# A change to a kernel

A Trainium2 kernel in raw Bass. Each change is traced through the code before it is run; then its result is given, and at the end why.

## The inputs

The reference program's inputs, by name, type and shape:

~~~text
x: float32 [6250, 128]
src: int32 [100000]
dst: int32 [100000]
edge_type_4: int32 [100000]
edge_type_64: int32 [100000]
edge_weight1: float32 [100000, 1]
L0_gnn_W1: float32 [4, 256, 128]
L0_gnn_b1: float32 [4, 128]
L0_gnn_W2: float32 [4, 128, 128]
L0_gnn_b2: float32 [4, 128]
L0_gnn_attn_w: float32 [4, 256]
L0_gnn_attn_b: float32 [4]
L0_gnn_w_ih: float32 [384, 128]
L0_gnn_w_hh: float32 [384, 128]
L0_gnn_b_ih: float32 [384]
L0_gnn_b_hh: float32 [384]
L0_gnn_ln_gamma: float32 [128]
L0_gnn_ln_beta: float32 [128]
L1_gnn_high_atts: float32 [1, 128]
L1_gnn_diff_atts: float32 [1, 128]
L2_gnn_weight: float32 [8, 128, 128]
L2_gnn_w_comp: float32 [64, 8]
L2_gnn_h_bias: float32 [128]
L2_gnn_loop_weight: float32 [128, 128]
L3_gnn_W1: float32 [128, 128]
L3_gnn_b1: float32 [128]
L3_gnn_W2: float32 [128, 128]
L3_gnn_b2: float32 [128]
L3_gnn_W3: float32 [128, 128]
L3_gnn_b3: float32 [128]
~~~

## The kernel

This version passes the check below. Parts that the changes do not touch are left out, as marked.

~~~python
import numpy as np
import concourse.bass as bass
from concourse import mybir
from contextlib import ExitStack
F32 = mybir.dt.float32
BF16 = mybir.dt.bfloat16
I32 = mybir.dt.int32
ALU = mybir.AluOpType
ACT = mybir.ActivationFunctionType
AX = mybir.AxisListType.X
ds = bass.ds
P = 128
N, E, H = 6250, 100000, 128
TYPES, RELS, BASES = 4, 64, 8
EPS = 1e-5
ALPHA = 0.5
LOWEST = -1e30
NW = -(-N // P) + 1
NP = NW * P
LASTW, LASTN = N // P, N % P
EC = -(-E // P)
LAST_EC = E - (P - 1) * EC
# ... lines 23 to 28 stand in the diff
GROUPS = TILES // G
TP = TILES + STEP
SLOTS = P * TILES
BUCKETS = TYPES * NW
REAL = TYPES * (NW - 1)
CHUNK = REAL // 2
VG = -(-(TILES + (TYPES - 1) * (NW - 1)) // G)
VT = VG * G
COLS = 4
KG = -(-EC // COLS)
BATCH = 4
PF, SF = 6, 2
F_SRC, F_SRCT, F_KEYB, F_KEY, F_REL, F_WEIGHT = range(6)
SW = H + 2
HW = H + 4
LAG0 = 3
REG_DVE, REG_PE, REG_SP = 32, 64, 96
def bcast_mid(ap, n):
    return ap.unsqueeze(1).to_broadcast([ap.shape[0], n, ap.shape[1]])
def bcast_last(ap, n):
    return ap.unsqueeze(2).to_broadcast([ap.shape[0], ap.shape[1], n])
class Scope:
    def __init__(self, nc, name):
        self.nc, self.name, self.ctx, self.work, self.sems = nc, name, ExitStack(), ExitStack(), []
    def __enter__(self):
        self.ctx.__enter__()
        return self
    def __exit__(self, *a):
        self.work.close()
        if self.sems and a[0] is None:
            with self.nc.Block() as block:
                @block.sync
                def _(sp):
                    for semaphore in self.sems:
                        sp.sem_clear(semaphore)
        return self.ctx.__exit__(*a)
    def sb(self, name, shape, dt=F32):
        return self.ctx.enter_context(self.nc.sbuf_tensor(f"{self.name}_{name}", shape, dt))
    def ps(self, name, shape, dt=F32):
        return self.ctx.enter_context(self.nc.psum_tensor(f"{self.name}_{name}", shape, dt))
    def sem(self, name):
        self.sems.append(self.ctx.enter_context(self.nc.semaphore(f"{self.name}_{name}")))
        return self.sems[-1]
    def block(self):
        return self.work.enter_context(self.nc.Block())
def chained(engine, semaphore):
    count = [0]
    def link(instruction):
        count[0] += 1
        instruction.then_inc(semaphore, 1)
        engine.wait_ge(semaphore, count[0])
    return link
def wait(engine, semaphore, value):
    if not isinstance(value, int) or value > 0:
        engine.wait_ge(semaphore, value)
def for_windows(engine, body):
    for z in range(2):
        body(z, z, True)
    with engine.Fori(1, NW // 2) as i:
        for z in range(2):
            body(2 * i + z, z, False)
def for_groups(engine, stages, ring=R, groups=GROUPS):
    lags = [lag for lag, _ in stages]
    iters = groups // ring
    def step(k, i, r):
        for lag, stage in stages:
            g = k - lag
            if not isinstance(g, int) or 0 <= g < groups:
                stage(g, (r - lag) % ring, i + (r - lag) // ring)
    for k in range(min(0, *lags, 0), ring):
        step(k, k // ring, k % ring)
    with engine.Fori(1, iters - 1) as i:
        for r in range(ring):
            step(ring * i + r, i, r)
    for k in range(ring * (iters - 1), groups + max(lags)):
        step(k, k // ring, k % ring)
def gather_groups(pool, ring, freed, gathered, parts):
    for g in range(GROUPS):
        slot = g % ring
# ... lines 108 to 116 stand in the diff
    def bring(w, z, first):
        wait(pool, q["turned"], w - 1)
        pool.sem_inc(q["turns"], 1)
        for whole, staged in parts:
            last = pool.tensor_copy(staged[:, z, :], flat(whole[:, ds(w, 1), :]))
        last.then_inc(q["brought"], 1)
    for_windows(pool, bring)
def for_steps(engine, stages):
    for_groups(engine, stages, 2, NW)
def norm_vector(v, link, q, X, Y, tmp, st, n, relu=True):
    link(v.tensor_reduce(st[:, 0, :], X[:, :, :], AX, ALU.add))
    link(v.tensor_scalar(st[:, 0, :], st[:, 0, :], 1.0 / H, None, ALU.mult))
    v.tensor_tensor(Y[:, :, :], X[:, :, :], bcast_last(st[:, 0, :], H), ALU.subtract).then_inc(q["centred"], 1)
    v.wait_ge(q["squared"], 2 * n + 1)
    link(v.tensor_reduce(st[:, 1, :], tmp[:, :, :], AX, ALU.add))
    v.tensor_scalar(st[:, 1, :], st[:, 1, :], 1.0 / H, EPS, ALU.mult, ALU.add).then_inc(q["centred"], 1)
    v.wait_ge(q["squared"], 2 * n + 2)
    link(v.reciprocal(st[:, 1, :], st[:, 2, :]))
    link(v.tensor_tensor(Y[:, :, :], Y[:, :, :], bcast_last(st[:, 1, :], H), ALU.mult))
    if relu:
        link(v.tensor_scalar(Y[:, :, :], Y[:, :, :], 0.0, None, ALU.max))
def norm_scalar(act, q, Y, tmp, st, n):
    act.wait_ge(q["centred"], 2 * n + 1)
    act.activation(tmp[:, :, :], Y[:, :, :], ACT.Square).then_inc(q["squared"], 1)
    act.wait_ge(q["centred"], 2 * n + 2)
    act.activation(st[:, 2, :], st[:, 1, :], ACT.Sqrt).then_inc(q["squared"], 1)
def load_nodes(sp, X, x, loaded):
    sp.dma_start(X[:, 0:LASTW, :], x[0:LASTW * P, :].rearrange("(w p) h -> p w h", p=P)).then_inc(loaded, 16)
    sp.dma_start(X[0:LASTN, LASTW, :], x[LASTW * P:N, :]).then_inc(loaded, 16)
class Ranking:
    def __init__(self, s, K, name, n, ring, bucket, slot, psum, total, moves, place):
        self.K, self.n, self.ring, self.bucket, self.slot, self.psum = K, n, ring, bucket, slot, psum
        self.total, self.moves = total, moves
        self.per = 512 // n if n > 128 else COLS
        self.next, self.part = place(n).bitcast(I32), place(n).bitcast(I32)
        self.pieces = place(n).bitcast(BF16).rearrange("p (z n) -> p z n", z=2)
        self.hot, self.used, self.summed, self.moved, self.based, self.ranked, self.picked = (
            s.sem(f"{name}_{x}") for x in ("hot", "used", "summed", "moved", "based", "ranked", "picked"))
    def columns(self, k):
        return range(COLS * k, min(COLS * (k + 1), EC))
    def hot_of(self, i, j, count=1):
        return self.ring[:, i % 4, j * self.n:(j + count) * self.n]
    def hots(self, v, i):
        wait(v, self.used, i - 3)
        wait(v, self.picked, i - KG - 3)
        for j, c in enumerate(self.columns(i % KG)):
            o = v.tensor_scalar(self.hot_of(i, j), self.K["iota_b"][:, 0:self.n], self.bucket[:, c:c + 1], None, ALU.is_equal)
        o.then_inc(self.hot, 1)
    def count_hots(self, v):
        for k in range(KG):
            self.hots(v, k)
        v.wait_ge(self.used, KG)
    def count(self, pe):
        for k in range(KG):
            pe.wait_ge(self.hot, k + 1)
            n = len(self.columns(k))
            for j in range(n):
                m = pe.matmul(self.total, self.K["ones_b"][:, :], self.hot_of(k, j), start=(k == 0 and j == 0), stop=(k == KG - 1 and j == n - 1))
            m.then_inc(self.used, 1)
    def rank(self, pe):
        def group_sum(k):
            pe.wait_ge(self.hot, KG + k + 1)
            wait(pe, self.moved, k - 1)
# ... lines 180 to 213 left out
    def pick(self, v, link, rows):
# ... lines 215 to 217 left out
        for k in range(KG):
# ... lines 219 to 228 left out
            if k % BATCH == BATCH - 1 or k == KG - 1:
                v.wait_ge(self.picked, k + 1)
                rows(COLS * (k // BATCH) * BATCH, min(COLS * (k + 1), EC))
def prologue(nc, A, D, K, region):
    with Scope(nc, "pro") as s:
# ... lines 234 to 239 left out
        src, dst, typ, rel = (view(EC).bitcast(I32) for _ in range(4))
        weight, bucket_d, slot_d = view(EC), view(EC), view(EC)
# ... lines 242 to 245 left out
        wini, keyi, keyi_s = (view(EC).bitcast(I32) for _ in range(3))
# ... lines 247 to 262 left out
        wa, wb = (after_norm(TYPES * SW).rearrange("p (t c) -> p t c", c=SW) for _ in range(2))
        bias = after_norm(TYPES * SW)[0:1, :].rearrange("p (t c) -> p t c", c=SW)
        after_norm(2 * TP - 3 * TYPES * SW)
        hot_s = after_norm(4 * COLS * NW // 2).bitcast(BF16).rearrange("p (z c) -> p z c", z=4)
        tcol_s, passed_s = (flat_x[0:NW, n * TP:(n + 1) * TP] for n in range(2))
        assert 2 * TP <= late[0]
        bucket_s, slot_s = after_norm(EC), after_norm(EC)
        oa = after_norm(2 * TYPES * SW).rearrange("p (z c) -> p z c", z=2)
        hs, hT = (after_norm(2 * P).rearrange("p (z c) -> p z c", z=2) for _ in range(2))
        payd = K["slots"][:, 0:EC, :]
        pays = K["pays"]
        row_d, row_s = s.sb("row_d", [P, EC], I32), K["row_s"]
        spare_d, spare = s.sb("spare_d", [P, SPARE]), s.sb("spare", [P, SPARE])
        rowi, tilei = s.sb("rowi", [P, COLS * BATCH], I32), s.sb("tilei", [P, COLS * BATCH], I32)
        rowf, tilef = s.sb("rowf", [P, COLS * BATCH]), s.sb("tilef", [P, COLS * BATCH])
        cols = s.sb("cols", [P, 8])
        nti, nt, end, off = s.sb("nti", [P, NW], I32), s.sb("nt", [P, NW]), s.sb("end", [P, NW]), s.sb("off", [P, NW])
        st = s.sb("st", [P, 3, NW])
        masks = s.sb("masks_f", [P, 4])
        K["masks"] = s.sb("masks", [P, 1], I32)
        K.update({n: s.sb(n, [P, P], BF16) for n in ("ones_b", "before_b", "rest_b")})
        bank = s.ps("bank", [P, 8, 512])
        names = ("memset", "iota", "made", "cleared", "loaded_d", "loaded_r", "patterned", "zeroed", "keys", "paid", "paid_s", "rows_d", "rows_s",
                 "dve", "pool", "cols", "passed", "table", "tabled", "ends", "x_cleared", "x_loaded", "centred", "squared", "normed",
                 "w_cleared", "w_loaded", "turned", "copied", "pa_done", "pb_done", "pa_out", "pb_out", "brought", "slots_in")
        q = {n: s.sem(n) for n in names}
        stored_a = [s.sem(f"stored_a{z}") for z in range(2)]
        D_ = Ranking(s, K, "d", BUCKETS, hot_d, bucket_d, slot_d, [[bank[:, 2 * z + h, :] for h in range(2)] for z in range(2)],
                     bank[:, 5, 0:BUCKETS], [bank[:, 4 + 2 * z, 0:BUCKETS] for z in range(2)], view)
        S_ = Ranking(s, K, "s", NW, hot_s, bucket_s, slot_s, [[bank[:, 4 + z, :]] for z in range(2)],
                     bank[:, 0, 0:NW], [bank[:, 1 + z, 0:NW] for z in range(2)], after_norm)
        X, hid = K["x"], K["h"]
        half = TYPES * SW // 2
        ptr, pa, pb = bank[:, 6:8, :], bank[:, 0:2, :], bank[:, 2:4, :]
        taba = D["tab_src"].rearrange("(w p t) c -> w p (t c)", p=P, t=TYPES)
        block = s.block()
        def edge_array(engine, t, a, semaphore):
            for p0, p1 in ((0, 112), (112, P - 1)):
                engine.dma_start(t[p0:p1, :], a[p0 * EC:p1 * EC].rearrange("(p c) -> p c", c=EC)).then_inc(semaphore, 16)
            engine.dma_start(t[P - 1:P, 0:LAST_EC], a[(P - 1) * EC:E].rearrange("(p c) -> p c", p=1)).then_inc(semaphore, 16)
        @block.sync
        def _(sp):
            sp.wait_ge(q["cleared"], 1)
            edge_array(sp, dst, A["dst"], q["loaded_d"])
            edge_array(sp, src, A["src"], q["loaded_r"])
            edge_array(sp, rel, A["edge_type_64"], q["loaded_r"])
            sp.wait_ge(q["patterned"], 1)
            sp.dma_start(D["slots_d"][0:SLOTS, :].rearrange("(p t) f -> p (t f)", t=TILES), zero).then_inc(q["zeroed"], 16)
            sp.wait_ge(q["patterned"], 2)
            sp.dma_start(D["slots_s"][0:SLOTS, :].rearrange("(p t) f -> p (t f)", t=TILES), zero_s).then_inc(q["zeroed"], 16)
            sp.wait_ge(q["x_cleared"], 1)
            load_nodes(sp, X, A["x"], q["x_loaded"])
            sp.wait_ge(q["w_cleared"], 1)
            for t in range(TYPES):
                sp.dma_start(wa[:, t, 0:H], A["L0_gnn_W1"][t, 0:H, :]).then_inc(q["w_loaded"], 16)
                sp.dma_start(wb[:, t, 0:H], A["L0_gnn_W1"][t, H:2 * H, :]).then_inc(q["w_loaded"], 16)
                sp.dma_start(wa[:, t, H:H + 1], A["L0_gnn_attn_w"][t, 0:H].rearrange("(p a) -> p a", a=1)).then_inc(q["w_loaded"], 16)
                sp.dma_start(wb[:, t, H:H + 1], A["L0_gnn_attn_w"][t, H:2 * H].rearrange("(p a) -> p a", a=1)).then_inc(q["w_loaded"], 16)
            sp.dma_start(bias[0:1, :, 0:H], A["L0_gnn_b1"].rearrange("(a t) h -> a t h", a=1)).then_inc(q["w_loaded"], 16)
            sp.dma_start(bias[0:1, :, H], A["L0_gnn_attn_b"].rearrange("(a t) -> a t", a=1), allow_slow_non_contiguous=True).then_inc(q["w_loaded"], 16)
            for w in range(NW):
                sp.wait_ge(q["pa_out"], w + 1)
                sp.dma_start(taba[w, :, :], oa[:, w % 2, :]).then_inc(stored_a[w % 2], 16)
            for z in range(2):
                sp.wait_ge(stored_a[z], 16 * (NW // 2))
            for z in range(2):
                sp.wait_ge(K["scattered"][z], 16 * (EC // 2))
            sp.dma_start(K["slots"][:, :, :], D["slots_d"][0:SLOTS, :].rearrange("(p t) f -> p t f", t=TILES)).then_inc(q["slots_in"], 16)
            sp.wait_ge(q["slots_in"], 16)
        @block.gpsimd
        def _(pool):
            link = chained(pool, q["pool"])
            pool.iota(K["iota"][:, :], [[1, K["iota"].shape[1]]], base=0, channel_multiplier=0,
                      allow_small_or_imprecise_dtypes=True).then_inc(q["iota"], 1)
            pool.iota(K["pid"][:, :], [[0, 1]], base=0, channel_multiplier=1,
                      allow_small_or_imprecise_dtypes=True).then_inc(q["iota"], 1)
            z = zero.rearrange("p (t f) -> p t f", f=PF)
            link(pool.memset(zero, 0.0))
            pool.memset(z[:, :, F_KEYB:F_KEY + 1], -1.0).then_inc(q["patterned"], 1)
            link(pool.memset(zero_s, 0.0))
            pool.memset(zero_s.rearrange("p (t f) -> p t f", f=SF)[:, :, 1:2], -1.0).then_inc(q["patterned"], 1)
            pool.iota(spare[:, :], [[P, SPARE]], base=SLOTS + P - 1, channel_multiplier=0,
                      allow_small_or_imprecise_dtypes=True).then_inc(q["iota"], 1)
            pool.iota(c3, [[TYPES - 1, NW], [1, TYPES]], base=1, channel_multiplier=0,
                      allow_small_or_imprecise_dtypes=True).then_inc(q["iota"], 1)
            pool.iota(tcol, [[1, VT]], base=0, channel_multiplier=0, allow_small_or_imprecise_dtypes=True).then_inc(q["iota"], 1)
            pool.iota(tlast, [[G, GROUPS]], base=G - 1, channel_multiplier=0,
                      allow_small_or_imprecise_dtypes=True).then_inc(q["iota"], 1)
            pool.wait_ge(q["zeroed"], 32)
            pool.wait_ge(q["paid"], 3)
# ... lines 353 to 358 stand in the diff
        def _(act):
            act.wait_ge(q["cleared"], 1)
            edge_array(act, typ, A["edge_type_4"], q["loaded_d"])
            edge_array(act, weight, A["edge_weight1"].rearrange("e a -> (e a)"), q["loaded_r"])
            act.wait_ge(q["loaded_r"], 16 * 9)
            act.activation(payd[:, :, F_SRC].bitcast(I32), src, ACT.Copy)
            act.activation(payd[:, :, F_REL], rel, ACT.Copy)
            act.activation(payd[:, :, F_WEIGHT], weight, ACT.Copy)
            act.wait_ge(q["keys"], 1)
            act.activation(payd[:, :, F_KEY], keyi, ACT.Copy).then_inc(q["paid"], 1)
            act.activation(pays[:, :, 0].bitcast(I32), dst, ACT.Copy)
            act.wait_ge(q["keys"], 2)
            act.activation(pays[:, :, 1], keyi_s, ACT.Copy).then_inc(q["paid_s"], 1)
            act.wait_ge(q["zeroed"], 32)
            norm_scalar(act, q, hid, tmp, st, 0)
            act.wait_ge(q["normed"], 1)
            def bring(w, z, turn):
                wait(act, q["turned"], w - 1)
                act.activation(hs[:, z, :], flat(hid[:, ds(w, 1), :]), ACT.Copy).then_inc(q["brought"], 1)
            def evacuate(w, z, turn):
                act.wait_ge(q["turned"], w + 1)
                wait(act, q["pb_done"], w - 1)
                act.activation(hT[:, z, :], ptr[:, z, 0:P], ACT.Copy).then_inc(q["copied"], 1)
                act.wait_ge(q["pa_done"], w + 1)
                if not isinstance(w, int) or w > 1:
                    act.wait_ge(stored_a[z], (w - z) * 8)
                act.activation(oa[:, z, :].rearrange("p (a c) -> p a c", a=2), pa[:, :, 0:half], ACT.Copy).then_inc(q["pa_out"], 1)
            for_steps(act, [(0, bring), (1, evacuate)])
        @block.vector
        def _(v):
            link = chained(v, q["dve"])
            for t, value in ((src, NP), (dst, NP), (typ, 0), (rel, 0)):
                v.memset(t[:, LAST_EC:EC], value)
            link(v.memset(weight[:, LAST_EC:EC], 0.0))
            v.nop().then_inc(q["cleared"], 1)
            v.memset(X[:, LASTW:NW, :], 0.0).then_inc(q["x_cleared"], 1)
            v.memset(K["ones"][:, :], 1.0)
            v.memset(K["ones_b"][:, :], 1.0)
            v.wait_ge(q["iota"], 2)
            link(v.tensor_scalar(K["ident"][:, :], K["iota"][:, 0:P], K["pid"][:, 0:1], None, ALU.is_equal))
            v.tensor_scalar(masks[:, 0:1], K["pid"][:, 0:1], 0.0, 63.0, ALU.is_equal, ALU.mult)
            v.tensor_scalar(masks[:, 1:2], K["pid"][:, 0:1], 1.0, 63.0 * 64, ALU.is_equal, ALU.mult)
            link(v.tensor_scalar(masks[:, 2:3], K["pid"][:, 0:1], 2.0, 63.0 * 64 * 64, ALU.is_equal, ALU.mult))
            link(v.tensor_reduce(masks[:, 3:4], masks[:, 0:3], AX, ALU.add))
            v.tensor_copy(K["masks"][:, :], masks[:, 3:4])
            v.tensor_copy(K["ident_b"][:, :], K["ident"][:, :])
            v.tensor_scalar(K["before_b"][:, :], K["iota"][:, 0:P], K["pid"][:, 0:1], None, ALU.is_gt)
            v.tensor_scalar(K["rest_b"][:, :], K["iota"][:, 0:P], K["pid"][:, 0:1], None, ALU.is_le)
            link(v.tensor_copy(K["iota_b"][:, :], K["iota"][:, 0:BUCKETS]))
            v.wait_ge(q["loaded_d"], 16 * 6)
            v.tensor_scalar(wini, dst, 7, None, ALU.logical_shift_right)
            link(v.tensor_scalar(keyi, dst, P - 1, None, ALU.bitwise_and))
            v.nop().then_inc(q["keys"], 1)
            link(v.scalar_tensor_tensor(bucket_d, wini, float(TYPES), typ, ALU.mult, ALU.add))
            D_.count_hots(v)
            v.wait_ge(q["iota"], 6)
            link(v.tensor_copy(total, D_.total))
            by_type = total.rearrange("p (w t) -> p w t", t=TYPES)
            link(v.tensor_reduce(ntd, by_type, AX, ALU.add))
            link(v.tensor_scalar(nti[:, :], ntd, float(P - 1), None, ALU.add))
            link(v.tensor_scalar(nti[:, :], nti[:, :], 7, None, ALU.logical_shift_right))
            link(v.tensor_scalar(ntd, nti[:, :], 1.0, None, ALU.max))
            link(v.tensor_tensor_scan(endd, ntd, K["ones"][:, 0:NW], 0.0, ALU.add, ALU.mult))
            link(v.tensor_tensor(offd, endd, ntd, ALU.subtract))
            starts = first.rearrange("p (w t) -> p w t", t=TYPES)
# ... lines 424 to 428 left out
            v.scalar_tensor_tensor(payd[:, :, F_SRCT].bitcast(I32), src, float(TYPES), typ, ALU.mult, ALU.add).then_inc(q["paid"], 1)
            v.scalar_tensor_tensor(payd[:, :, F_KEYB], bucket_d, float(P), keyi, ALU.mult, ALU.add).then_inc(q["paid"], 1)
            link(v.tensor_scalar(spare_d[:, :], wini[:, LAST_EC:EC], float(NW), None, ALU.is_equal))
            link(v.tensor_tensor(spare_d[:, :], spare_d[:, :], spare[:, :], ALU.mult))
            def rows_of(slot, row, done):
                def rows(c0, c1):
# ... lines 435 to 444 left out
                    v.scalar_tensor_tensor(row[:, c0:c1], rowf[:, 0:n], float(TILES), tilef[:, 0:n], ALU.mult, ALU.add).then_inc(done, 1)
# ... lines 446 to 484 left out
            v.tensor_scalar(pairs_of(REG_PE, 2 * G + 1)[:, :, 0:G], fours(inti, REG_PE), R0 * G - 1, None, ALU.bitwise_and)
# ... lines 486 to 566 left out
            for_windows(pe, products)
            pe.wait_ge(q["pa_out"], NW)
            pe.wait_ge(q["pb_out"], NW)
            S_.count(pe)
            S_.rank(pe)
            pe.wait_ge(q["ends"], 2)
            pe.matmul(bank[0:NW, 7, 0:1], end[0:1, :], K["ones"][0:1, 0:1], start=True, stop=True).then_inc(q["cols"], 1)
            pe.wait_ge(q["passed"], 2)
            for h in range(2):
                m = pe.matmul(bank[0:1, 6 + h, 0:TP // 2], K["ones"][0:NW, 0:1], passed_s[:, h * (TP // 2):(h + 1) * (TP // 2)], start=True, stop=True)
            m.then_inc(q["table"], 1)
def load_windows_of(nc, K, side, g, before=0):
    if isinstance(g, int):
        first = max(G * g - before, 0)
        at = slice(first, G * (g + 1))
    else:
        at = ds(g * G - before, G + before)
    _, windows = nc.values_load_multi_w_load_instructions(
        K["tile_win"][0:1, side, at], engines=[mybir.EngineType.DVE], min_val=0, max_val=NW - 1,
        skip_runtime_bounds_check_because="the chip clamps the windows to NW - 1 as it works them out")
    return [windows[0]] * (G + before - len(windows)) + list(windows)
def edges0(nc, A, D, K, region):
    with Scope(nc, "edge0") as s:
        place = K["x"][:, :, :].rearrange("p w h -> p (w h)")
        used = [0]
        def view(n):
            used[0] += n
            return place[:, used[0] - n:used[0]]
        rows = view(R0 * G * SW).rearrange("p (r c) -> p r c", c=SW)
        hotT = view(2 * G * P).rearrange("p (z n) -> p z n", z=2)
        hidden = view(2 * G * SW).rearrange("p (z g c) -> p z g c", z=2, g=G)
        assert used[0] <= NW * H
        hot = s.sb("hot", [P, 4, G, P])
        p_t = s.ps("p_t", [P, 2, 512])
        p_h = s.ps("p_h", [P, 2, 2, 512])
        p_a = s.ps("p_a", [P, 2, 512])
        q = {n: s.sem(n) for n in ("counted", "hot", "turned", "copied", "summed", "scored", "hidden", "product", "added",
                                   "tiles_in", "freed")}
        gathered = [K["pool_sems"].pop() for _ in range(R0)]
        block = s.block()
        slots, regs = K["slots"], K["regs"]
        sums, table = region[:, 0:BUCKETS, :], region[:, 1:BUCKETS + 1, :]
        two = G // 2
        def load_registers(engine, row, g, n, most, first=0, count=None):
            count = count or n
            at = slice(g * n + first, g * n + first + count) if isinstance(g, int) else ds(g * n + first, count)
            _, values = nc.values_load_multi_w_load_instructions(
                regs[row:row + 1, at], engines=[engine], min_val=0, max_val=most,
                skip_runtime_bounds_check_because="the chip bounds the tiles and buckets as it works them out")
            return list(values)
        @block.sync
        def _(sp):
            def tile_in(g, slot, turn):
                sp.wait_ge(gathered[slot], 16 * G * (turn + 1))
                sp.sem_inc(q["tiles_in"], 1)
            def tile_out(g, slot, turn):
                at = slice(g, g + 1) if isinstance(g, int) else ds(g, 1)
                pairs = sp.value_load(regs[REG_SP:REG_SP + 1, at], min_val=1, max_val=VG)
                sp.wait_ge(q["summed"], pairs)
                sp.sem_inc(q["freed"], 1)
            for_groups(sp, [(0, tile_in), (LAG0, tile_out)], R0)
        @block.gpsimd
        def _(pool):
# ... lines 630 to 635 stand in the diff
        def _(v):
            v.memset(hidden[:, :, :, H + 1:H + 2], 1.0).then_inc(q["counted"], 1)
            def hots(g, slot, turn):
                tiles = load_registers(mybir.EngineType.DVE, REG_DVE, g, 2 * G, TILES - 1, 0, G)
                wait(v, q["product"], g - 3)
                for j in range(G):
                    o = v.tensor_scalar(hot[:, slot, j, :], K["iota"][:, 0:P], slots[:, ds(tiles[j], 1), F_KEYB],
                                        K["negoff"][:, ds(G * g + j, 1)], ALU.subtract, ALU.is_equal)
                o.then_inc(q["hot"], 1)
            def accumulate(g, slot, turn):
                buckets = load_registers(mybir.EngineType.DVE, REG_DVE, g, 2 * G, BUCKETS - 1, G, G)
                v.wait_ge(q["product"], g + 1)
                for j in range(G):
                    at = flat(sums[:, ds(buckets[j], 1), :])
                    wait(v, q["added"], G * g + j)
                    v.scalar_tensor_tensor(at, at, K["keep"][:, ds(G * g + j, 1)], p_a[:, j // two, (j % two) * SW:(j % two + 1) * SW],
                                           ALU.mult, ALU.add).then_inc(q["added"], 1)
            for_groups(v, [(-1, hots), (3, accumulate)], 4, VG)
        @block.tensor
        def _(pe):
            def turn_hots(g, slot, turn):
                pe.wait_ge(q["hot"], g + 1)
                wait(pe, q["copied"], g - 1)
                for j in range(G):
                    m = pe.transpose(p_t[:, slot % 2, j * P:(j + 1) * P], hot[:, slot, j, :], K["ident"][:, :])
                m.then_inc(q["turned"], 1)
            def inputs(g, slot, turn):
                n = 2 * G + 1
                places = load_registers(mybir.EngineType.PE, REG_PE, g, n, R0 * G - 1, 0, G)
                buckets = load_registers(mybir.EngineType.PE, REG_PE, g, n, BUCKETS - 1, G, G)
                last = slice(g * n + 2 * G, (g + 1) * n) if isinstance(g, int) else ds(g * n + 2 * G, 1)
                groups = pe.value_load(regs[REG_PE:REG_PE + 1, last], min_val=1, max_val=GROUPS)
                pe.wait_ge(q["copied"], g + 1)
                wait(pe, q["hidden"], g - 1)
                pe.wait_ge(q["tiles_in"], groups)
                for j in range(G):
                    at = p_h[:, slot % 2, j // two, (j % two) * SW:(j % two) * SW + H + 1]
                    pe.matmul(at, K["ident"][:, :], flat(rows[:, ds(places[j], 1), 0:H + 1]), start=True, stop=False)
                    m = pe.matmul(at, hotT[:, slot % 2, j * P:(j + 1) * P], flat(table[:, ds(buckets[j], 1), 0:H + 1]), start=False, stop=True)
                m.then_inc(q["summed"], 1)
            def outputs(g, slot, turn):
                pe.wait_ge(q["hidden"], g + 1)
                wait(pe, q["added"], G * g)
                for j in range(G):
                    m = pe.matmul(p_a[:, j // two, (j % two) * SW:(j % two + 1) * SW], hot[:, slot, j, :], hidden[:, slot % 2, j, :], start=True, stop=True)
                m.then_inc(q["product"], 1)
            pe.wait_ge(q["counted"], 1)
            for_groups(pe, [(0, turn_hots), (2, outputs), (1, inputs)], 4, VG)
        @block.scalar
        def _(act):
            def copy_hots(g, slot, turn):
                act.wait_ge(q["turned"], g + 1)
                wait(act, q["summed"], g - 1)
                act.activation(hotT[:, slot % 2, :], p_t[:, slot % 2, :], ACT.Copy).then_inc(q["copied"], 1)
            def hide(g, slot, turn):
                z = slot % 2
                act.wait_ge(q["summed"], g + 1)
                wait(act, q["product"], g - 1)
                act.activation(hidden[:, z, :, H].rearrange("p (a b) -> p a b", a=2), p_h[:, z, :, :][:, :, H:H + SW + 1:SW],
                               ACT.Sigmoid).then_inc(q["scored"], 1)
                act.wait_ge(q["scored"], g + 1)
                for j in range(G):
                    a = act.activation(hidden[:, z, j, 0:H], p_h[:, z, j // two, (j % two) * SW:(j % two) * SW + H], ACT.Relu,
# ... lines 699 to 702 left out
def middle(nc, A, D, K, region):
# ... lines 704 to 706 left out
    with Scope(nc, "mid") as s:
        comp = s.sb("comp", [RELS, BASES])
        rel = s.sb("rel", [P, 2, G, 1], BF16)
        relhot = s.sb("relhot", [RELS, 2, G, P])
        coef = s.sb("coef", [P, 2, G, BASES])
        place = X[:, :, :].rearrange("p w h -> p (w h)")
        used = [0]
        def view(n, z=1, parts=P):
            used[0] += n
            assert used[0] <= NW * H
            at = place[0:parts, used[0] - n:used[0]]
            return at.rearrange("p (z c) -> p z c", z=z) if z > 1 else at
        w2 = view(TYPES * H, TYPES)
        b2 = view(H, parts=TYPES)
        wi, wh = view(3 * H), view(3 * H)
        bi, bh = view(3 * H, parts=1), view(3 * H, parts=1)
        sT = view(2 * TYPES * P, 2)
        hs, hT = view(2 * H, 2), view(2 * P, 2)
        accs = view(2 * TYPES * SW, 2)
        cT = view(2 * P, 2, TYPES)
        aT = view(2 * P, 2)
        rz = view(4 * H, 2)
        new = view(4 * H).rearrange("p (z a h) -> p z a h", z=2, a=2)
        st = s.sb("st", [P, 3, NW])
        gb = s.sb("gb", [P, 2, H])
        hd = s.sb("hd", [P, 2, H])
        tmp = flat_region[:, 0:NW * H].rearrange("p (w h) -> p w h", w=NW)
        rows = flat_region[:, NW * H:NW * (H + HW)].rearrange("p (w c) -> p w c", w=NW)
        p_s = s.ps("p_s", [P, 2, 512])
        p_h = s.ps("p_h", [P, 2, 512])
        p_a = s.ps("p_a", [P, 2, 512])
        p_g = s.ps("p_g", [P, 2, 512])
        p_r, p_c = p_s[0:RELS, :, :], p_g[:, :, 0:G * BASES]
        q = {n: s.sem(n) for n in ("comp_in", "rel_staged", "rel_row", "relhot_done", "coef_sum", "coef_done",
                                   "counted", "loaded", "turned", "s_copied", "h_copied", "agg", "agg_copied",
                                   "gates", "rz_done", "arg", "tanh_done", "step", "gru_done", "h_brought", "a_brought",
                                   "cleared", "x_loaded", "dve", "centred", "squared", "ready", "rows_tanh", "rows_done", "stored", "degree", "root")}
        coef_out = [s.sem(f"coef_out{z}") for z in range(2)]
        block = s.block()
        slots = K["slots"]
        LOADS = 1 + 1 + 4
        @block.sync
        def _(sp):
            sp.dma_start(comp[:, :], A["L2_gnn_w_comp"]).then_inc(q["comp_in"], 16)
            sp.dma_start(w2, A["L0_gnn_W2"].rearrange("t k h -> k t h")).then_inc(q["loaded"], 16)
            sp.dma_start(b2, A["L0_gnn_b2"]).then_inc(q["loaded"], 16)
            for t, n in ((wi, "w_ih_t"), (wh, "w_hh_t")):
                sp.dma_start(t[:, :], A[n]).then_inc(q["loaded"], 16)
            for t, n in ((bi, "L0_gnn_b_ih"), (bh, "L0_gnn_b_hh")):
                sp.dma_start(t[:, :], A[n].rearrange("(a n) -> a n", a=1)).then_inc(q["loaded"], 16)
            for j, n in enumerate(("L0_gnn_ln_gamma", "L0_gnn_ln_beta")):
                sp.dma_start(gb[:, j, :], A[n].rearrange("(a h) -> a h", a=1).to_broadcast([P, H])).then_inc(q["x_loaded"], 16)
            for j, n in enumerate(("L1_gnn_high_atts", "L1_gnn_diff_atts")):
                sp.dma_start(hd[:, j, :], A[n].to_broadcast([P, H])).then_inc(q["x_loaded"], 16)
            def store(g, slot, turn):
                sp.wait_ge(q["coef_done"], g + 1)
                sp.dma_start(D["coef"][:, ds(g * (G * BASES), G * BASES)],
                             coef[:, slot % 2, :, :].rearrange("p g b -> p (g b)")).then_inc(coef_out[slot % 2], 16)
            for_groups(sp, [(0, store)])
            for z in range(2):
                sp.wait_ge(coef_out[z], 8 * GROUPS)
            sp.wait_ge(q["cleared"], 1)
            load_nodes(sp, X, A["x"], q["x_loaded"])
            sp.wait_ge(q["rows_done"], 1)
            sp.dma_start(D["tab1"].rearrange("(w p) c -> p w c", p=P), rows).then_inc(q["stored"], 16)
            sp.wait_ge(q["stored"], 16)
            for z in range(2):
                sp.wait_ge(K["scattered"][2 + z], 16 * (EC // 2))
# ... lines 775 to 780 stand in the diff
        def _(pe):
            pe.wait_ge(q["comp_in"], 16)
            def relation_rows(g, slot, turn):
                pe.wait_ge(q["rel_staged"], g + 1)
                wait(pe, q["relhot_done"], g - 1)
                for j in range(G):
                    m = pe.matmul(p_r[:, slot % 2, j * P:(j + 1) * P], rel[:, slot % 2, j, :].to_broadcast([P, RELS]), K["ident_b"][:, :],
                                  start=True, stop=True)
                m.then_inc(q["rel_row"], 1)
            def relation_coefs(g, slot, turn):
                pe.wait_ge(q["relhot_done"], g + 1)
                wait(pe, q["coef_done"], g - 1)
                for j in range(G):
                    m = pe.matmul(p_c[:, slot % 2, j * BASES:(j + 1) * BASES], relhot[:, slot % 2, j, :], comp[:, :], start=True, stop=True)
                m.then_inc(q["coef_sum"], 1)
            for_groups(pe, [(0, relation_rows), (1, relation_coefs)])
            pe.wait_ge(q["loaded"], 16 * LOADS)
            def turn(w, z, _):
                wait(pe, q["s_copied"], w - 1)
                wait(pe, q["h_copied"], 2 * (w - 1))
                pe.wait_ge(q["h_brought"], w + 1)
                pe.wait_ge(q["a_brought"], w + 1)
                a = accs[:, z, :].rearrange("p (t c) -> p t c", c=SW)
                for t in range(TYPES):
                    pe.transpose(p_s[:, z, t * P:(t + 1) * P], a[:, t, 0:H], K["ident"][:, :])
                pe.transpose(p_h[:, z, 0:P], hs[:, z, :], K["ident"][:, :])
                pe.transpose(p_h[0:TYPES, z, P:2 * P], a[:, :, H], K["ident"][:, :]).then_inc(q["turned"], 1)
            def products(w, z, _):
                pe.wait_ge(q["s_copied"], w + 1)
                pe.wait_ge(q["h_copied"], 2 * (w + 1))
                wait(pe, q["agg_copied"], w - 1)
                for t in range(TYPES):
                    pe.matmul(p_a[:, z, 0:P], w2[:, t, :], sT[:, z, t * P:(t + 1) * P], start=(t == 0), stop=False)
                pe.matmul(p_a[:, z, 0:P], b2[:, :], cT[:, z, :], start=False, stop=True).then_inc(q["agg"], 1)
                pe.wait_ge(q["agg_copied"], w + 1)
                wait(pe, q["gru_done"], w - 1)
                g, one = p_g[:, z, :], K["ones"][0:1, :]
                pe.matmul(g[:, 0:2 * H], aT[:, z, :], wi[:, 0:2 * H], start=True, stop=False)
                pe.matmul(g[:, 0:2 * H], hT[:, z, :], wh[:, 0:2 * H], start=False, stop=False)
                pe.matmul(g[:, 0:2 * H], one, bi[:, 0:2 * H], start=False, stop=False)
                pe.matmul(g[:, 0:2 * H], one, bh[:, 0:2 * H], start=False, stop=True)
                pe.matmul(g[:, 2 * H:3 * H], aT[:, z, :], wi[:, 2 * H:3 * H], start=True, stop=False)
                pe.matmul(g[:, 2 * H:3 * H], one, bi[:, 2 * H:3 * H], start=False, stop=True)
                pe.matmul(g[:, 3 * H:4 * H], hT[:, z, :], wh[:, 2 * H:3 * H], start=True, stop=False)
                pe.matmul(g[:, 3 * H:4 * H], one, bh[:, 2 * H:3 * H], start=False, stop=True).then_inc(q["gates"], 1)
            for_steps(pe, [(0, turn), (1, products)])
        @block.scalar
        def _(act):
            def relations(g, slot, turn):
                wait(act, q["rel_row"], g - 1)
                act.activation(rel[:, slot % 2, :, :], slots[:, ds(g * G, G), F_REL:F_REL + 1], ACT.Copy).then_inc(q["rel_staged"], 1)
            for_groups(act, [(0, relations)])
            def bring(w, z, _):
                wait(act, q["turned"], w - 1)
                act.activation(hs[:, z, :], flat(hid[:, ds(w, 1), :]), ACT.Copy).then_inc(q["h_brought"], 1)
            def gates(w, z, _):
                act.wait_ge(q["turned"], w + 1)
                wait(act, q["agg"], w - 1)
                act.activation(sT[:, z, :], p_s[:, z, :], ACT.Copy).then_inc(q["s_copied"], 1)
                act.wait_ge(q["agg"], w + 1)
                wait(act, q["gates"], w - 1)
                act.activation(aT[:, z, :], p_a[:, z, 0:P], ACT.Copy).then_inc(q["agg_copied"], 1)
                act.wait_ge(q["gates"], w + 1)
                wait(act, q["gru_done"], w - 1)
                act.activation(rz[:, z, :], p_g[:, z, 0:2 * H], ACT.Sigmoid).then_inc(q["rz_done"], 1)
# ... lines 846 to 911 left out
def edges1(nc, D, K, acc):
    with Scope(nc, "edge1") as s:
# ... lines 914 to 933 left out
        gathered = [K["pool_sems"].pop() for _ in range(R1)]
# ... lines 935 to 939 left out
        def _(pool):
            pool.wait_ge(q["loaded"], 16)
            gather_groups(pool, R1, q["sums"], gathered, [(rows, D["tab1"], slots, 0)])
        @block.scalar
        def _(act):
            act.wait_ge(q["loaded"], 16)
            act.wait_ge(q["cleared"], 1)
            def scores(g, slot, turn):
                act.wait_ge(q["other_done"], g + 1)
                act.wait_ge(gathered[slot], 16 * G * (turn + 1))
# ... lines 950 to 1148 left out
def edges2(nc, D, K, acc):
# ... lines 1150 to 1153 left out
    with Scope(nc, "edge2") as s:
# ... lines 1155 to 1159 left out
        gathered = [K["pool_sems"].pop() for _ in range(R)]
# ... lines 1161 to 1166 left out
        def _(pool):
            gather_groups(pool, R, q["product"], gathered, [(rows, D["tab2"], slots, F_SRC)])
        @block.scalar
        def _(act):
            act.wait_ge(q["loaded"], 16)
            def scale(g, slot, turn):
                act.wait_ge(gathered[slot], 16 * G * (turn + 1))
# ... lines 1174 to 1180 left out
        def _(v):
# ... lines 1182 to 1186 left out
            def chain(g, slot, turn):
                sums = not isinstance(g, int) or g >= 2
                w = load_windows_of(nc, K, 0, g - 2) if sums else None
                v.wait_ge(gathered[slot], 16 * G * (turn + 1))
# ... lines 1191 to 1194 left out
                done = 0
                for b in range(2, VB):
                    for j in range(G):
                        if sums and (j == 0 or (b, j) == (VB - 1, G // 2)):
                            accumulate(g - 2, (slot - 2) % R, done, w)
                            done += 1
# ... lines 1201 to 1206 left out
                if sums:
                    for j in range(done, G):
# ... lines 1209 to 1249 left out
def table3(nc, A, D, K, layer, own):
    hid = K["h"]
    with Scope(nc, f"tab3_{layer}") as s:
# ... lines 1253 to 1260 left out
        def _(sp):
            sp.dma_start(wt[:, :], A[f"L3_gnn_W{layer}"]).then_inc(q["loaded"], 16)
            parts = 5
            n = NW // parts
            for j in range(parts):
                sp.wait_ge(q["out"], n * (j + 1))
                sp.dma_start(tab[:, n * j:n * (j + 1), :], own[:, n * j:n * (j + 1), :]).then_inc(q["stored"], 16)
            sp.wait_ge(q["stored"], 16 * parts)
# ... lines 1269 to 1296 left out
def edges3(nc, D, K, layer, acc):
    with Scope(nc, f"edge3_{layer}") as s:
# ... lines 1299 to 1302 left out
        gathered = [K["pool_sems"].pop() for _ in range(R3)]
# ... lines 1304 to 1306 left out
        def _(pool):
            gather_groups(pool, R3, q["product"], gathered, [(rows, D[f"tab3_{layer}"], slots, F_SRC)])
# ... lines 1309 to 1325 left out
        def _(pe):
            def products(g, slot, turn):
                pe.wait_ge(q["onehot_done"], g + 1)
                pe.wait_ge(gathered[slot], 16 * G * (turn + 1))
# ... lines 1330 to 1362 left out
def build(nc, A, out, stop=99):
# ... lines 1364 to 1372 left out
    with Scope(nc, "all") as s:
        K = {
# ... lines 1375 to 1379 left out
            "pool_sems": [s.ctx.enter_context(nc.semaphore(f"pool_dma{n}")) for n in range(R0 + R + 3 * R3 + R1)],
            "scattered": [s.ctx.enter_context(nc.semaphore(f"scattered{z}")) for z in range(4)],
# ... lines 1382 to 1385 left out
        with Scope(nc, "acc0") as a:
            K["pays"], K["row_s"] = a.sb("pays", [P, EC, SF]), a.sb("row_s", [P, EC], I32)
# ... lines 1388 to 1425 left out
~~~

## The check

Each version is built for the chip and then run in the instruction-level simulator with its race detector on. The run must end, and the outputs must be finite and agree with the reference within bounds. A version can fail by a data race, a semaphore race, a deadlock, NaN or inf, wrong values, a read of memory that it has not written, or a refusal by the build. The simulator fills memory that was never written with NaN and refuses most reads of bytes that still belong to an earlier tile. The race detector takes semaphore waits and drains, with what follows from them, as order. Queue order serves between TensorE's matmuls and transposes, except in the row-tile case below; on another engine it does not order a compute instruction's write after an earlier compute instruction's read, whatever the distance. It also counts as data races, when nothing orders them, two engines on one PSUM bank and 32-partition quadrant, reads included; two matmuls from different row tiles of one tiling mode into one bank and quadrant; and two Pool instructions in which different Q7 cores both read or both write the same 16 partitions, the cores being counted from each operand's start partition. A wait on an engine's compute instruction covers its earlier compute instructions. Most reads of SBUF or PSUM bytes last written under another tensor's name are refused, padding included.

## Change 1, to the kernel above

~~~diff
--- before.py
+++ after.py
@@ -23,6 +23,7 @@
 SPARE = EC - LAST_EC
 G, R, R1 = 4, 4, 8
 R3 = 8
+FLIGHT = 3
 R0 = 8
 STEP = 32
 TILES = -(-(-(-E // P) + NW) // STEP) * STEP
@@ -108,9 +109,16 @@
         wait(pool, freed, g - ring + 1)
         for j in range(G):
             for rows, table, slots, field in parts:
+                landed(pool, gathered, G * g + j - FLIGHT, ring)
                 index = slots[:, G * g + j, field:field + 1].bitcast(I32)
                 pool.indirect_dma_start(out=rows[:, slot, j, :], out_offset=None, in_=table[:, :],
                                         in_offset=bass.IndirectOffsetOnAxis(ap=index, axis=0)).then_inc(gathered[slot], 16)
+def landed(pool, gathered, tile, ring):
+    if tile >= 0:
+        pool.wait_ge(gathered[tile // G % ring], 16 * (G * (tile // G // ring) + tile % G + 1))
+def scattered(pool, semaphores, column):
+    if column >= 0:
+        pool.wait_ge(semaphores[column % 2], 16 * (column // 2 + 1))
 def flat(ap):
     return ap.rearrange("p a f -> p (a f)")
 def bring_windows(pool, q, parts):
@@ -353,6 +361,7 @@
             for c in range(EC):
                 if c % (COLS * BATCH) == 0:
                     pool.wait_ge(q["rows_d"], c // (COLS * BATCH) + 1)
+                scattered(pool, K["scattered"][0:2], c - FLIGHT)
                 pool.indirect_dma_start(out=D["slots_d"][:, :], out_offset=bass.IndirectOffsetOnAxis(ap=row_d[:, c:c + 1], axis=0),
                                         in_=payd[:, c, :], in_offset=None).then_inc(K["scattered"][c % 2], 16)
         @block.scalar
@@ -630,6 +639,7 @@
             for g in range(GROUPS):
                 wait(pool, q["freed"], g - R0 + 1)
                 for j in range(G):
+                    landed(pool, gathered, G * g + j - FLIGHT, R0)
                     pool.indirect_dma_start(out=rows[:, (g % R0) * G + j, :], out_offset=None, in_=D["tab_src"][:, :],
                                             in_offset=bass.IndirectOffsetOnAxis(ap=slots[:, G * g + j, F_SRCT:F_SRCT + 1].bitcast(I32), axis=0)).then_inc(gathered[g % R0], 16)
         @block.vector
@@ -775,6 +785,7 @@
         @block.gpsimd
         def _(pool):
             for c in range(EC):
+                scattered(pool, K["scattered"][2:4], c - FLIGHT)
                 pool.indirect_dma_start(out=D["slots_s"][:, :], out_offset=bass.IndirectOffsetOnAxis(ap=K["row_s"][:, c:c + 1], axis=0),
                                         in_=K["pays"][:, c, :], in_offset=None).then_inc(K["scattered"][2 + c % 2], 16)
         @block.tensor
~~~

### Trace

1. Hunks in order.
 - `FLIGHT = 3` is new.
 - `gather_groups` calls `landed(...)` before each gather. Two module helpers, `landed` and `scattered`, put Pool waits on `gathered[...]` and on a pair of `K["scattered"]`.
 - Prologue: a wait before each scatter to `slots_d`, on `K["scattered"][0:2]`.
 - `edges0`: a wait before each gather into `rows`, on the R0 = 8 `gathered` semaphores.
 - `middle`: a wait before each scatter to `slots_s`, on `K["scattered"][2:4]`.
 - No buffer, bank, tag or operand changes.

2. Constants. EC = ceil(100000/128) = 782 and NW = 49 + 1 = 50. TILES is 782 + 50 = 832, already a multiple of 32, so GROUPS = 208. `GROUPS`, `EC`, `c` and `g` are Python ints in these loops, so `tile >= 0` and `column >= 0` are decided while tracing. Both helpers are module functions called after definition; their textual place below `gather_groups` does no harm.

3. Can the new waits block for ever? Prologue, c = 3: `scattered(pool, ..., 0)` waits for `semaphores[0] >= 16`. Scatters 0 and 2 were already issued and each adds 16. Middle trip, c = 400: column 397, semaphore 1, value 16 * 199; the odd columns 1..397 number 199, all issued. Last, c = 781: column 778, semaphore 0, 16 * 390; the even columns 0..778 number 390. Every target is covered by earlier issues on the same queue. No deadlock here.

4. Same question for gathers. `edges0`, g = 0, j = 3: `landed` gets tile 0, `gathered[0]`, value 16. g = 8, j = 0: tile 29, slot 29 // 4 % 8 = 7, value 16 * (4 * 0 + 1 + 1) = 32, which tiles 28 and 29 supply. Last, g = 207, j = 3: tile 828, group 207, slot 7, turn 25, value 16 * (100 + 0 + 1) = 1616. Counts agree with `tile_in`'s `16 * G * (turn + 1)`, that is 1664 at the end of turn 25. With ring 4 in `edges2` the formula uses `ring`, so it follows the slot. The waits need only issued DMAs; the `freed` wait stays before them. This closes as to reachability.

5. Does one particular set of increments meet each wait? Prologue, c = 3, before issue: scatters 0, 1 and 2 may be in flight. Column 0 and column 2 both do `.then_inc(K["scattered"][c % 2], 16)` on semaphore 0. The wait is `>= 16` there, meant for column 0. Nothing has waited between issuing columns 0 and 2, since `column >= 0` is false for c = 0, 1, 2. The `rows_d` wait at c = 0 says nothing of their completion.
 The Trainium skill's page DMA: Bandwidth & Descriptors states that a DMA's 16 engines finish independently, and that two DMAs in flight sharing one semaphore can let a later one's increments fill the earlier one's count. So 16 may come from column 2, or from a mixture.

6. Could queue order save it? The same page says nothing orders DMAs across the 16 engines, and that completion is not ordered by issue. All come from Pool, but an engine's program order covers issue only. The check's rule that a wait on an engine's compute instruction covers its earlier compute instructions does not help: the scatters are DMAs. The suspicion does not close.

7. Steady state: at c = 400, column 397 is waited for while column 399 (also odd) has been issued. The wait at c = 399 covered 396, the one at c = 398 covered 395. So 397 and 399 are both outstanding on semaphore 1 with target 16 * 199. The fault recurs on every trip: distance 3 with two semaphores always leaves a same-parity later DMA.

8. Gathers: g = 0, j = 3 waits `gathered[0] >= 16` with tiles 0, 1, 2 all incrementing `gathered[0]`. Any of the three can meet it. At j = 0 of g = 1, tile 1, target 32, tiles 1, 2, 3 outstanding: again ambiguous. At j = 2 of g = 1, tile 3, target 64: all four increments are needed, so that one is exact. The consumers still wait for the whole 64 per turn, and `freed` holds the next turn's increments back, so the data they read are complete.

9. Effect on data: the original final waits (`16 * (EC // 2)` = 6256 on each scatter semaphore) need all 391 increments, so values remain right and no consumer reads early. Memory hazards do not grow. The middle scatters repeat step 5 on semaphores 2 and 3.

10. Weighing: values, progress and operands look sound. The intermediate waits added to Pool can be met by different increments, first in the prologue at c = 3, regardless of schedule as an unordered pair. The remaining doubt is whether the detector takes Pool's DMAs on one queue as completing in order. The forecast is a semaphore race on `K["scattered"][0]`.

Verdict before the run: it fails with a semaphore race (chance of passing: 14 in 100).

### Result

The version failed with a semaphore race.

~~~text
SemaphoreRace: Pool (I-222) waits for semaphore $144 scattered0 >= 16, which can be met by Pool (I-213) (incremented it to 16) and also by Pool (I-219) (incremented it to 32): on hardware the wait may pass after either.
~~~

## Trying a fix

Step 5 found it: $144 scattered0 is the prologue's semaphore 0, I-213 column 0's scatter (to 16), I-219 column 2's (to 32), I-222 the wait at c = 3. Step 8's gather waits share the slip. Each wait must cover everything issued on its semaphore.

~~~diff
--- before.py
+++ after.py
@@ -115,6 +115,6 @@
                                         in_offset=bass.IndirectOffsetOnAxis(ap=index, axis=0)).then_inc(gathered[slot], 16)
 def landed(pool, gathered, tile, ring):
-    if tile >= 0:
-        pool.wait_ge(gathered[tile // G % ring], 16 * (G * (tile // G // ring) + tile % G + 1))
+    if tile >= 0 and tile % G in (0, G - 1):
+        pool.wait_ge(gathered[tile // G % ring], 16 * (G * (tile // G // ring) + min(tile % G + FLIGHT, G)))
 def scattered(pool, semaphores, column):
     if column >= 0:
@@ -362,5 +362,5 @@
                 if c % (COLS * BATCH) == 0:
                     pool.wait_ge(q["rows_d"], c // (COLS * BATCH) + 1)
-                scattered(pool, K["scattered"][0:2], c - FLIGHT)
+                scattered(pool, K["scattered"][0:2], c - 2)
                 pool.indirect_dma_start(out=D["slots_d"][:, :], out_offset=bass.IndirectOffsetOnAxis(ap=row_d[:, c:c + 1], axis=0),
                                         in_=payd[:, c, :], in_offset=None).then_inc(K["scattered"][c % 2], 16)
@@ -786,5 +786,5 @@
         def _(pool):
             for c in range(EC):
-                scattered(pool, K["scattered"][2:4], c - FLIGHT)
+                scattered(pool, K["scattered"][2:4], c - 2)
                 pool.indirect_dma_start(out=D["slots_s"][:, :], out_offset=bass.IndirectOffsetOnAxis(ap=K["row_s"][:, c:c + 1], axis=0),
                                         in_=K["pays"][:, c, :], in_offset=None).then_inc(K["scattered"][2 + c % 2], 16)
~~~

Before scatter c, only column c - 2 can be outstanding on its semaphore, so the target is exact. Gathers wait at j = 2 for the previous group's four and at j = 3 for the three issued in their own group. At most two scatters or three gathers stay in flight, and every target counts only issued DMAs, so no deadlock arises. The remaining risk is a different fault hidden by the early stop, perhaps in a left-out part; it looks small. Chance of passing: 90 in 100.

The patched version passed the check.

The run confirms that the patch cures the reported race; the patched version was not run on a chip. Scatters now keep at most two in flight instead of `FLIGHT`'s three, and gathers drain their own three at j = 3, so some overlap is given up. The new gather count is exact because its target needs all the gathers issued so far on that semaphore. The gather and `slots_s` hunks were not tested alone. The sentence that each wait must cover everything issued on its semaphore is right for these loops, where nothing else orders the DMAs, but too strict in general: an issued DMA whose increment is ordered after those that the wait counts may be left out.

## Why change 1 failed

The deciding rule is the Trainium skill's (DMA: Bandwidth & Descriptors): DMAs on one queue need not complete in order, and two in flight on one semaphore can fill each other's count. Before the change these loops had no partial-count wait, and the printed consumers waited for full totals.

On a chip the wait could really pass early, but it only throttles: the printed consumers wait for full totals before reading, so by the code no data is harmed. Not run on a chip.

The trace in hindsight. Step 5 decided it. Step 7's counts at c = 400 are right, but its sentence that the waits at c = 399 and c = 398 covered columns 396 and 395 is false: those waits are ambiguous in the same way (at c = 398 the target is 16 * 198 with 199 odd columns issued, so column 397 can stand in for 395), and earlier columns may be outstanding too. For the same reason step 8's "tiles 1, 2, 3 outstanding" leaves out tile 0. Neither slip changes the verdict. The result settles the doubt left in step 10: the checker does not take Pool's DMAs on one queue as completing in order. The same fault in the gathers (step 8) and in the `slots_s` scatters (step 9) has no run of its own, and the patched version has neither. Step 8's remark that `freed` holds back the next turn rests on left-out lines for edges1 to edges3; for edges0 `tile_out` is printed.

To carry over. When a change adds a wait on a partial count of a DMA semaphore, list every DMA that increments that semaphore and is not ordered after the wait, above all those already issued. The wait is exact if its target needs all of their increments, or if each one it leaves out is ordered after the increments that it counts.
